# A change to a kernel

A Trainium2 kernel in Tile for eight cores. Each change is traced through the code before it is run; then its result is given, and at the end why.

## The inputs

From the reference program:

~~~python
kernel_name = 'mk_adaln_d1_jaxref_r8_0be8da'
~~~

The reference program's inputs, by name, type and shape, before any split over the cores:

~~~text
L0_attn_x: bfloat16 [8, 512, 128]
L0_attn_pre_norm_w: bfloat16 [128]
L0_attn_conv_w: bfloat16 [128, 1, 4]
L0_attn_conv_b: bfloat16 [128]
L0_attn_w_a: bfloat16 [128, 128]
L0_attn_w_i: bfloat16 [128, 128]
L0_attn_w_v: bfloat16 [128, 128]
L0_attn_out_proj_w: bfloat16 [128, 128]
L0_attn_decay_bias: bfloat16 [128]
L0_attn_ffn_norm_w: bfloat16 [128]
L0_attn_w_gate_up: bfloat16 [1024, 128]
L0_attn_w_down: bfloat16 [128, 512]
L0_ffn_gamma: bfloat16 [128]
L0_ffn_beta: bfloat16 [128]
L0_ffn_Wr: bfloat16 [128, 8]
L0_ffn_br: bfloat16 [8]
L0_ffn_W1: bfloat16 [8, 128, 512]
L0_ffn_b1: bfloat16 [8, 512]
L0_ffn_W2: bfloat16 [8, 512, 128]
L0_ffn_b2: bfloat16 [8, 128]
L0_c: bfloat16 [8, 128]
L0_wmod: bfloat16 [128, 768]
~~~

## The kernel

This version passes the check below.

~~~python
from contextlib import ExitStack
from concourse import mybir
from concourse.masks import make_identity
F32 = mybir.dt.float32
BF = mybir.dt.bfloat16
ALU = mybir.AluOpType
ACT = mybir.ActivationFunctionType
AX = mybir.AxisListType
ET = mybir.EngineType
ALL = ("core_a", "core_b", "hbm")
LNEXP = "natural_log_exp_and_others"
def input_shard_spec():
    return {"L0_attn_x": (ALL, None, None), "L0_c": (ALL, None)}
def kernel(tc, ins, outs):
    nc = tc.nc
    pe, act, dve, pool, sp = nc.tensor, nc.scalar, nc.vector, nc.gpsimd, nc.sync
    out = outs[0]
    g = lambda k: ins[k][(slice(None),) * len(ins[k].shape)]
    with ExitStack() as es:
        sb = es.enter_context(tc.sbuf_pool(name="sb", bufs=1))
        ps = es.enter_context(tc.psum_pool(name="ps", bufs=1))
        def S(shape, dt, name):
            return sb.tile(shape, dt, name=name)
        def bank(tag, bufs, shape=(128, 512), dt=F32):
            return ps.tile(list(shape), dt, name=tag, tag=tag, bufs=bufs)
        W = lambda: bank("w", 4)
        TR = lambda: bank("tr", 1, (128, 512), BF)
        HV = lambda t_, h: t_[:, 256 * h:256 * h + 256]
        es.enter_context(tc.manual_schedule(engines={ET.PE, ET.Activation, ET.DVE, ET.Pool, ET.SP}))
        def load(t_, src):
            sp.dma_start(out=t_, in_=src)
        def col(k):
            t_ = S([128, 1], BF, "c_" + k)
            src = g(k)
            load(t_[:], src.rearrange("a d -> d a") if len(src.shape) == 2 else src.rearrange("(d a) -> d a", a=1))
            return t_
        x_sb = S([128, 2, 2, 128], BF, "x_sb")
        xv = g("L0_attn_x")[0].rearrange("(h p j) d -> p h j d", p=128, j=2)
        load(x_sb[:, 0], xv[:, 0])
        cT = col("L0_c")
        load(x_sb[:, 1], xv[:, 1])
        wmod = S([128, 768], BF, "wmod")
        load(wmod[:, 0:256], g("L0_wmod")[:, 0:256])
        wq = S([128, 3, 128], BF, "wq")
        for i, k in enumerate(["L0_attn_w_v", "L0_attn_w_a", "L0_attn_w_i"]):
            load(wq[:, i, :], g(k))
        load(wmod[:, 256:768], g("L0_wmod")[:, 256:768])
        cw = S([128, 4], BF, "cw")
        load(cw[:], g("L0_attn_conv_w").rearrange("d a k -> d (a k)"))
        pnw = col("L0_attn_pre_norm_w")
        cvb = col("L0_attn_conv_b")
        dcb = col("L0_attn_decay_bias")
        wo = S([128, 128], BF, "wo")
        load(wo[:], g("L0_attn_out_proj_w"))
        wgu = S([128, 2, 4, 128], BF, "wgu")
        load(wgu[:], g("L0_attn_w_gate_up").rearrange("(h p c) d -> p h c d", h=2, c=4))
        fnw = col("L0_attn_ffn_norm_w")
        wd = S([128, 128, 4], BF, "wd")
        load(wd[:], g("L0_attn_w_down").rearrange("d (p c) -> d p c", c=4))
        w1 = S([128, 8, 128, 4], BF, "w1")
        w2 = S([128, 8, 4, 128], BF, "w2")
        b1 = S([128, 8, 4], BF, "b1")
        load(w2[:, 0:4], g("L0_ffn_W2")[0:4].rearrange("e (p c) h -> p e c h", c=4))
        load(b1[:], g("L0_ffn_b1").rearrange("e (p c) -> p e c", c=4))
        load(w2[:, 4:8], g("L0_ffn_W2")[4:8].rearrange("e (p c) h -> p e c h", c=4))
        b2 = S([8, 128], BF, "b2")
        load(b2[:], g("L0_ffn_b2"))
        load(w1[:, 0:4], g("L0_ffn_W1")[0:4].rearrange("e d (p c) -> d e p c", c=4))
        gam = col("L0_ffn_gamma")
        bet = col("L0_ffn_beta")
        wr = S([128, 8], BF, "wr")
        load(wr[:], g("L0_ffn_Wr"))
        br = S([1, 8], BF, "br")
        load(br[:], g("L0_ffn_br").rearrange("(a e) -> a e", a=1))
        load(w1[:, 4:8], g("L0_ffn_W1")[4:8].rearrange("e d (p c) -> d e p c", c=4))
        act.preload_act_table_set(LNEXP)
        om = S([128, 128], BF, "om")
        dve.memset(om[:], 1.0 / 128)
        junk = S([128, 512], BF, "junk")
        dve.memset(junk[:], 0.0)
        ident = S([128, 128], BF, "ident")
        make_identity(nc, ident[:])
        identf = S([128, 128], F32, "identf")
        pool.tensor_copy(identf[:], ident[:])
        eln = S([128, 1], F32, "eln")
        dve.memset(eln[:], 1e-5)
        erm = S([128, 1], F32, "erm")
        dve.memset(erm[:], 1e-6)
        hnT = S([128, 515], BF, "hnT")
        dve.memset(hnT[:, 0:3], 0.0)
        ones1 = S([1, 128], BF, "ones1")
        dve.memset(ones1[:], 1.0)
        ones8 = S([8, 8], F32, "ones8")
        dve.memset(ones8[:], 1.0)
        onesc = S([128, 256], F32, "onesc")
        pool.memset(onesc[:], 1.0)
        RBf = S([128, 8 * 33], BF, "RBf")
        pool.memset(RBf[:], 0.0)
        RB = RBf[:, 0:256].rearrange("p (e c q) -> p e c q", e=8, c=4)
        def warm(n, cols=256):
            t_ = bank("jk", 1)
            for _ in range(n):
                pe.matmul(t_[:, 0:cols], om[:], junk[:, 0:cols], start=True, stop=True)
        warm(12)
        xs = lambda h, j: x_sb[:, h, j, :]
        mv = S([128, 2, 2, 2], F32, "mv")
        st = S([128, 2, 2, 6], F32, "st")
        lnv = S([128, 2, 2], F32, "lnv")
        rs = S([128, 2, 2], F32, "rs")
        z = S([128, 2, 2, 128], F32, "z")
        ce_ = S([128, 1], F32, "ce_")
        sc_ = S([128, 1], BF, "sc_")
        mod = S([128, 6], F32, "mod")
        sa, ca, ga, sb_, cb, gb = [mod[:, i:i + 1] for i in range(6)]
        def stats(h):
            for j in range(2):
                dve.bn_stats(st[:, h, j, :], xs(h, j))
            for j in range(2):
                dve.bn_aggr(mv[:, h, j, :], st[:, h, j, :])
        def rstd(h):
            act.activation(lnv[:, h], mv[:, h, :, 1], ACT.Ln, bias=eln[:])
            act.activation(rs[:, h], lnv[:, h], ACT.Exp, scale=-0.5)
        hT = S([128, 512], F32, "hT")
        hb = S([128, 512], BF, "hb")
        sq = S([128, 512], BF, "sq")
        lnr = S([128, 512], F32, "lnr")
        R = S([128, 512], F32, "R")
        tj = lambda ap: ap.rearrange("d (p j) -> d j p", j=2)
        zps = [None, None]
        def znorm(h):
            for j in range(2):
                dve.tensor_scalar(z[:, h, j], xs(h, j), mv[:, h, j, 0:1], rs[:, h, j:j + 1], op0=ALU.subtract, op1=ALU.mult)
        def ztr(h):
            zps[h] = W()
            for j in range(2):
                pe.transpose(zps[h][:, j * 128:(j + 1) * 128], z[:, h, j], identf[:])
        def hmod(h):
            dve.tensor_scalar(tj(HV(hT, h)), zps[h][:, 0:256].rearrange("d (j p) -> d j p", j=2), ca, sa, op0=ALU.mult, op1=ALU.add)
        def rms(h, src, dst, eps, lnt, Rt):
            mp_ = W()
            pe.matmul(mp_[:, 0:256], om[:], HV(dst, h), start=True, stop=True)
            act.activation(HV(lnt, h), mp_[:, 0:256], ACT.Ln, bias=eps[:])
            act.activation(HV(Rt, h), HV(lnt, h), ACT.Exp, scale=-0.5)
        stats(0)
        act.activation(ce_[:], cT[:], ACT.Exp, scale=-1.0)
        rstd(0)
        dve.tensor_scalar(ce_[:], ce_[:], 1.0, None, op0=ALU.add)
        dve.bn_stats(st[:, 1, 0, :], xs(1, 0))
        dve.reciprocal(ce_[:], ce_[:])
        dve.bn_stats(st[:, 1, 1, :], xs(1, 1))
        dve.tensor_tensor(sc_[:], ce_[:], cT[:], op=ALU.mult)
        for j in range(2):
            dve.bn_aggr(mv[:, 1, j, :], st[:, 1, j, :])
        rstd(1)
        mp = W()
        mpb = bank("xo", 2)
        def modcol(i, o):
            one = i in (1, 4)
            pe.matmul(o, wmod[:, 128 * i:128 * i + 128], sc_[:], start=True, stop=not one)
            if one:
                pe.matmul(o, ones1[:], ones1[:, 0:1], start=False, stop=True)
        for i in range(2):
            modcol(i, mp[:, i:i + 1])
        znorm(0)
        warm(2)
        ztr(0)
        dve.tensor_copy(mod[:, 0:2], mp[:, 0:2])
        znorm(1)
        wqp = TR()
        for j in range(3):
            pe.transpose(wqp[:, j * 128:(j + 1) * 128], wq[:, j, :], ident[:])
        ztr(1)
        hmod(0)
        hmod(1)
        for i in range(2, 6):
            modcol(i, mpb[:, i:i + 1])
        warm(5)
        wqT = S([128, 3, 128], BF, "wqT")
        act.copy(wqT[:].rearrange("p a b -> p (a b)"), wqp[:, 0:384])
        act.activation(HV(sq, 0), HV(hT, 0), ACT.Square)
        act.activation(HV(sq, 1), HV(hT, 1), ACT.Square)
        mp_ = [W(), W()]
        for h in range(2):
            pe.matmul(mp_[h][:, 0:256], om[:], HV(sq, h), start=True, stop=True)
            warm(2)
        act.activation(HV(lnr, 0), mp_[0][:, 0:256], ACT.Ln, bias=erm[:])
        act.activation(HV(lnr, 1), mp_[1][:, 0:256], ACT.Ln, bias=erm[:])
        act.activation(HV(R, 0), HV(lnr, 0), ACT.Exp, scale=-0.5)
        act.activation(HV(R, 1), HV(lnr, 1), ACT.Exp, scale=-0.5)
        act.preload_act_table_set("sigmoid_and_others")
        scw = S([128, 4], F32, "scw")
        dve.tensor_tensor(scw[:], cw[:], pnw[:].to_broadcast([128, 4]), op=ALU.mult)
        wk = S([128, 4, 3, 128], BF, "wk")
        def taps(k):
            dve.tensor_scalar(wk[:, k].rearrange("p a b -> p (a b)"), wqT[:].rearrange("p a b -> p (a b)"), scw[:, k:k + 1], None, op0=ALU.mult)
        dve.tensor_copy(mod[:, 2:6], mpb[:, 2:6])
        for k in range(4):
            taps(k)
        woT = S([128, 3, 128], BF, "woT")
        wot0 = bank("tr", 1)
        pe.matmul(wot0[:, 0:128], wo[:], ident[:], start=True, stop=True)
        dve.tensor_copy(woT[:, 0], wot0[:, 0:128])
        bias = S([128, 3], F32, "bias")
        bp = W()
        for j in range(3):
            pe.matmul(bp[:, j:j + 1], wqT[:, j, :], cvb[:], start=True, stop=True)
        warm(3)
        for h in range(2):
            dve.tensor_tensor(hnT[:, 3 + 256 * h:259 + 256 * h], HV(hT, h), HV(R, h), op=ALU.mult)
        Cm = S([128, 128], BF, "Cm")
        pool.tensor_tensor(Cm[:], ident[:], om[:], op=ALU.subtract)
        for h in range(2):
            pool.tensor_copy(HV(hb, h), HV(hT, h))
        sgn = S([128, 2], F32, "sgn")
        m2 = mod[:, 2:6:3]
        pool.tensor_scalar(sgn[:], m2, 0.0, 2.0, op0=ALU.is_ge, op1=ALU.mult)
        pool.tensor_scalar(sgn[:], sgn[:], -1.0, None, op0=ALU.add)
        pool.tensor_tensor(m2, m2, sgn[:], op=ALU.mult)
        pool.tensor_scalar(m2, m2, 0.25, None, op0=ALU.max)
        pool.tensor_tensor(m2, m2, sgn[:], op=ALU.mult)
        gbc = S([128, 2, 128], BF, "gbc")
        gs = S([128, 2], F32, "gs")
        pool.tensor_copy(gs[:, 0:1], gb)
        pool.tensor_tensor(gs[:, 1:2], gb, sb_, op=ALU.mult)
        gc = S([128, 1], F32, "gc")
        pool.tensor_tensor(gc[:], gb, cb, op=ALU.mult)
        sbc = S([128, 1], BF, "sbc")
        pool.tensor_copy(sbc[:], sb_)
        fnwf = S([128, 1], F32, "fnwf")
        pool.tensor_copy(fnwf[:], fnw[:])
        gbe = S([128, 2], F32, "gbe")
        b1f = S([128, 8, 4], F32, "b1f")
        dga = S([128, 128], BF, "dga")
        dgaC = S([128, 128], BF, "dgaC")
        dve.tensor_copy(bias[:], bp[:, 0:3])
        dve.tensor_tensor(bias[:, 1:2], bias[:, 1:2], dcb[:], op=ALU.add)
        dve.tensor_scalar(dga[:], ident[:], ga, None, op0=ALU.mult)
        dve.tensor_scalar(dgaC[:], Cm[:], ga, None, op0=ALU.mult)
        dve.tensor_copy(gbc[:], gs[:].unsqueeze(2).to_broadcast([128, 2, 128]))
        a = S([128, 512], F32, "a")
        ig = S([128, 512], F32, "ig")
        vb = S([128, 512], F32, "vb")
        iv = S([128, 512], F32, "iv")
        a2 = S([128, 512], F32, "a2")
        def gate(h, j, q):
            for k in range(4):
                pe.matmul(q[:, 0:256], wk[:, k, j, :], hnT[:, k + 256 * h:k + 256 * h + 256], start=(k == 0), stop=(k == 3))
            return q
        qa0 = gate(0, 1, W())
        qa1 = gate(1, 1, W())
        qi0 = gate(0, 2, W())
        qv0 = gate(0, 0, bank("tr", 1))
        qi1 = gate(1, 2, W())
        qv1 = gate(1, 0, bank("tr", 1))
        dve.tensor_scalar(HV(vb, 0), qv0[:, 0:256], bias[:, 0:1], None, op0=ALU.add)
        gp = bank("xo", 2)
        pe.matmul(gp[:, 0:128], gbc[:, 0], ident[:], start=True, stop=True)
        pe.matmul(gp[:, 128:256], gbc[:, 1], ident[:], start=True, stop=True)
        pe.matmul(gp[:, 256:257], Cm[:], sbc[:], start=True, stop=True)
        wop = bank("xo", 2)
        pe.matmul(wop[:, 0:128], wo[:], dgaC[:], start=True, stop=True)
        pe.matmul(wop[:, 128:256], wo[:], dga[:], start=True, stop=True)
        gpa = S([128, 257], BF, "gpa")
        gbb, sgb = gpa[:, 0:128], gpa[0:1, 128:256]
        csb = S([128, 1], F32, "csb")
        act.activation(HV(a, 0), qa0[:, 0:256], ACT.Sigmoid, bias=bias[:, 1:2])
        act.activation(HV(a, 1), qa1[:, 0:256], ACT.Sigmoid, bias=bias[:, 1:2])
        act.activation(HV(ig, 0), qi0[:, 0:256], ACT.Sigmoid, bias=bias[:, 2:3])
        act.activation(HV(ig, 1), qi1[:, 0:256], ACT.Sigmoid, bias=bias[:, 2:3])
        act.copy(gpa[:], gp[:, 0:257])
        act.copy(csb[:], gp[:, 256:257])
        act.copy(woT[:, 1:3].rearrange("p a b -> p (a b)"), wop[:, 0:256])
        act.preload_act_table_set("sqrt_and_others")
        ac = S([128, 512], F32, "ac")
        cd = S([128, 512], F32, "cd")
        w = S([128, 512], F32, "w_")
        s_ = S([128, 512], F32, "s_")
        rec = S([128, 512], BF, "rec")
        def decay(h):
            dve.tensor_scalar(HV(ac, h), HV(a, h), 1e-10, None, op0=ALU.max)
            for n in range(4):
                c0 = 256 * h + 64 * n
                dve.tensor_tensor_scan(cd[:, c0:c0 + 64], ac[:, c0:c0 + 64], onesc[:, 0:64], 1e10, op0=ALU.mult, op1=ALU.mult)
        for h in range(2):
            pool.tensor_tensor(HV(a2, h), HV(a, h), HV(a, h), op=ALU.mult)
        decay(0)
        dve.tensor_scalar(HV(vb, 1), qv1[:, 0:256], bias[:, 0:1], None, op0=ALU.add)
        decay(1)
        for h in range(2):
            pool.tensor_tensor(HV(iv, h), HV(vb, h), HV(ig, h), op=ALU.mult)
        wguT = S([128, 2, 4, 128], BF, "wguT")
        wdT = S([128, 4, 128], BF, "wdT")
        wdTc = S([128, 4, 128], BF, "wdTc")
        xT = S([128, 512], BF, "xT")
        wgp = [ps.tile([128, 512], BF, name="w", tag="w", bufs=4), ps.tile([128, 512], BF, name="xo", tag="xo", bufs=2)]
        wdp = bank("tr", 1)
        wdp2 = bank("xo", 2)
        for hf in range(2):
            for c in range(4):
                pe.transpose(wgp[hf][:, c * 128:(c + 1) * 128], wgu[:, hf, c, :], ident[:])
        for c in range(4):
            pe.matmul(wdp[:, c * 128:(c + 1) * 128], wd[:, :, c], dgaC[:], start=True, stop=True)
        for c in range(4):
            pe.matmul(wdp2[:, c * 128:(c + 1) * 128], wd[:, :, c], dga[:], start=True, stop=True)
        xtp = ps.tile([128, 512], BF, name="w", tag="w", bufs=4)
        for h in range(2):
            for j in range(2):
                pe.transpose(xtp[:, 256 * h + 128 * j:256 * h + 128 * j + 128], xs(h, j), ident[:])
        warm(6)
        for h in range(2):
            act.activation(HV(w, h), HV(a2, h), ACT.Sqrt, scale=-1.0, bias=1.0)
        act.preload_act_table_set(LNEXP)
        act.copy(xT[:].rearrange("d (h p j) -> d h j p", h=2, j=2), xtp[:].rearrange("d (h j p) -> d h j p", h=2, j=2))
        for h in range(2):
            if h == 0:
                for h_ in range(2):
                    dve.scalar_tensor_tensor(HV(cd, h_), HV(cd, h_), 1.0, HV(iv, h_), op0=ALU.min, op1=ALU.mult)
            dve.scalar_tensor_tensor(HV(s_, h), HV(w, h), 1e-4, HV(cd, h), op0=ALU.max, op1=ALU.mult)
            if h == 0:
                dve.tensor_tensor_scan(HV(rec, 0), HV(ac, 0), HV(s_, 0), 0.0, op0=ALU.mult, op1=ALU.add)
        dve.tensor_tensor_scan(HV(rec, 1), HV(ac, 1), HV(s_, 1), rec[:, 255:256], op0=ALU.mult, op1=ALU.add)
        pool.tensor_copy(gbe[:, 0:1], gam[:])
        pool.tensor_copy(gbe[:, 1:2], bet[:])
        pool.tensor_copy(b1f[:], b1[:])
        Mcb = S([128, 128], BF, "Mcb")
        pool.tensor_scalar(RBf[:].rearrange("p (e k) -> p e k", k=33)[:, :, 0:32:8], b1[:], 0.0, None, op0=ALU.max)
        w2g = S([128, 8, 4, 128], BF, "w2g")
        for e in range(8):
            pool.tensor_tensor(w2g[:, e], w2[:, e], gbb.unsqueeze(1).to_broadcast([128, 4, 128]), op=ALU.mult)
        sq2 = S([128, 512], BF, "sq2")
        lnr2 = S([128, 512], F32, "lnr2")
        R2 = S([128, 512], F32, "R2")
        hn2T = S([128, 512], BF, "hn2T")
        x1s, xos = [], []
        for h in range(2):
            x1 = W()
            x1s.append(x1)
            pe.matmul(x1[:, 0:256], ident[:], HV(hb, h), start=True, stop=False)
            pe.matmul(x1[:, 0:256], woT[:, 0], HV(rec, h), start=False, stop=True)
            act.activation(HV(sq2, h), x1[:, 0:256], ACT.Square)
            warm(2)
            if h == 0:
                for h_ in range(2):
                    dve.tensor_scalar(wguT[:, h_].rearrange("p a b -> p (a b)"), wgp[h_][:], fnwf[:], None, op0=ALU.mult)
            rms(h, None, sq2, erm, lnr2, R2)
            warm(4)
            dve.tensor_tensor(HV(hn2T, h), x1[:, 0:256], HV(R2, h), op=ALU.mult)
            if h == 0:
                dve.tensor_copy(wdTc[:].rearrange("p a b -> p (a b)"), wdp[:])
            else:
                dve.tensor_copy(wdT[:].rearrange("p a b -> p (a b)"), wdp2[:])
        dgc = S([128, 128], BF, "dgc")
        dve.tensor_scalar(dgc[:], ident[:], gc[:], None, op0=ALU.mult)
        dve.tensor_scalar(Mcb[:], Cm[:], cb, None, op0=ALU.mult)
        act.preload_act_table_set("silu_and_others")
        av = S([128, 4, 512], BF, "av")
        ces = [(e, c) for e in range(8) for c in range(4)]
        tk = lambda ap, h, j: tj(HV(ap, h))[:, j, :]
        xcb = S([128, 512], BF, "xcb")
        sq3 = S([128, 512], BF, "sq3")
        lnr3 = S([128, 512], F32, "lnr3")
        R3 = S([128, 512], F32, "R3")
        zb = S([128, 512], BF, "zb")
        sq4 = S([128, 512], BF, "sq4")
        lnr4 = S([128, 512], F32, "lnr4")
        R4 = S([128, 512], F32, "R4")
        xh = S([128, 512], BF, "xh")
        xnT = S([128, 512], BF, "xnT")
        hc, hd, m3, m4 = xos, [None, None], [None, None], [None, None]
        def b2_sq3(h):
            dve.tensor_copy(HV(xcb, h), hc[h][:, 0:256])
            dve.tensor_tensor(HV(sq3, h), HV(xcb, h), HV(xcb, h), op=ALU.mult)
            m3[h] = W()
            pe.matmul(m3[h][:, 0:256], om[:], HV(sq3, h), start=True, stop=True)
        def b2_ln3(h):
            act.activation(HV(lnr3, h), m3[h][:, 0:256], ACT.Ln, bias=eln[:])
        def b2_exp3(h):
            act.activation(HV(R3, h), HV(lnr3, h), ACT.Exp, scale=-0.5)
            dve.tensor_tensor(HV(zb, h), hc[h][:, 0:256], HV(R3, h), op=ALU.mult)
            hd[h] = W()
            pe.matmul(hd[h][:, 0:256], Mcb[:], HV(zb, h), start=True, stop=True)
        def b2_sq4(h):
            act.activation(HV(sq4, h), hd[h][:, 0:256], ACT.Square, bias=csb[:])
            m4[h] = W()
            pe.matmul(m4[h][:, 0:256], om[:], HV(sq4, h), start=True, stop=True)
        def b2_ln4(h):
            act.activation(HV(lnr4, h), m4[h][:, 0:256], ACT.Ln, bias=eln[:])
        def b2_exp4(h):
            act.activation(HV(R4, h), HV(lnr4, h), ACT.Exp, scale=-0.5)
            dve.scalar_tensor_tensor(HV(xh, h), hd[h][:, 0:256], csb[:], HV(R4, h), op0=ALU.add, op1=ALU.mult)
        bs = [None]
        def bs_mm(h, lhs, rhs, stop=False):
            for j in range(2):
                t = 2 * h + j
                pe.matmul(bs[0][:, t * 128:(t + 1) * 128], lhs(j), rhs(j), start=False, stop=stop)
        def xo_pre(h):
            xo = bank("xo", 2)
            xos.append(xo)
            pe.matmul(xo[:, 0:256], dgaC[:], HV(hb, h), start=True, stop=False)
            pe.matmul(xo[:, 0:256], Cm[:], HV(xT, h), start=False, stop=False)
            pe.matmul(xo[:, 0:256], woT[:, 1], HV(rec, h), start=False, stop=False)
        def glu(h, c):
            gp = W()
            pe.matmul(gp[:, 0:256], wguT[:, 0, c, :], HV(hn2T, h), start=True, stop=True)
            pe.matmul(gp[:, 256:512], wguT[:, 1, c, :], HV(hn2T, h), start=True, stop=True)
            sl = sb.tile([128, 256], F32, name="sl", tag="sl", bufs=4)
            act.activation(sl[:], gp[:, 0:256], ACT.Silu)
            dve.tensor_tensor(HV(av[:, c], h), sl[:], gp[:, 256:512], op=ALU.mult)
        glu(0, 0)
        glu(0, 1)
        xo_pre(0)
        glu(0, 2)
        glu(0, 3)
        xo_pre(1)
        for c in range(4):
            glu(1, c)
        act.preload_act_table_set(LNEXP)
        cp = bank("tr", 1)
        def cemm(n):
            for _ in range(n):
                e, c = ces.pop(0)
                pe.matmul(cp[0:8, 0:128], RB[:, e, c, :], w2g[:, e, c, :], start=(e + c == 0), stop=(e == 7 and c == 3))
        def bs_av(h, c0, c1):
            for c in range(c0, c1):
                bs_mm(h, lambda j: tk(av[:, c], h, j), lambda j: wdT[:, c, :])
        for c in range(4):
            pe.matmul(xos[0][:, 0:256], wdTc[:, c, :], HV(av[:, c], 0), start=False, stop=(c == 3))
        for c in range(4):
            pe.matmul(xos[1][:, 0:256], wdTc[:, c, :], HV(av[:, c], 1), start=False, stop=(c == 3))
        cemm(2)
        b2_sq3(0)
        cemm(4)
        b2_sq3(1)
        b2_ln3(0)
        b2_ln3(1)
        cemm(18)
        b2_exp3(0)
        b2_exp3(1)
        ce = S([8, 128], F32, "ce")
        cb2 = S([8, 128], F32, "cb2")
        dd = S([8, 128], BF, "dd")
        cemm(4)
        b2_sq4(0)
        cemm(4)
        b2_sq4(1)
        dve.tensor_copy(ce[:], cp[0:8, 0:128])
        dve.tensor_tensor(cb2[:], b2[:], gbb[0:8, :], op=ALU.mult)
        dve.tensor_tensor(cb2[:], ce[:], cb2[:], op=ALU.add)
        b2_ln4(0)
        b2_ln4(1)
        tp = bank("tr", 1)
        pe.matmul(tp[0:8, 0:128], ones8[:], cb2[:], start=True, stop=True)
        dve.tensor_tensor(dd[:], tp[0:8, 0:128], ce[:], op=ALU.subtract)
        bs[0] = bank("jk", 1)
        pe.matmul(bs[0][:], om[:], junk[:], start=True, stop=False)
        for h in range(2):
            bs_mm(h, lambda j: ident[:], lambda j: xs(h, j))
            bs_mm(h, lambda j: tk(hb, h, j), lambda j: dga[:])
            bs_mm(h, lambda j: tk(rec, h, j), lambda j: woT[:, 2])
        bs_av(0, 0, 4)
        bs_av(1, 0, 2)
        b2_exp4(0)
        b2_exp4(1)
        for h in range(2):
            dve.tensor_scalar(HV(xnT, h), HV(xh, h), gbe[:, 0:1], gbe[:, 1:2], op0=ALU.mult, op1=ALU.add)
        def bs_rest():
            bs_av(1, 2, 4)
            for h in range(2):
                bs_mm(h, lambda j: tk(zb, h, j), lambda j: dgc[:])
                bs_mm(h, lambda j: ones1[:], lambda j: sgb)
        lg = S([128, 4, 8], F32, "lg")
        t8 = S([128, 4, 8], F32, "t8")
        G = S([128, 4, 8], F32, "G")
        mk = S([128, 4, 8], F32, "mk")
        sm = S([128, 4], F32, "sm")
        GT = S([8, 512], BF, "GT")
        bc = lambda ap: ap.to_broadcast([128, 4, 8])
        lp = bank("xo", 2)
        for h in range(2):
            for j in range(2):
                t = 2 * h + j
                pe.matmul(lp[:, t * 8:t * 8 + 8], tk(xnT, h, j), wr[:], start=True, stop=False)
                pe.matmul(lp[:, t * 8:t * 8 + 8], ones1[:], br[:], start=False, stop=True)
        def router(k):
            if k == 0:
                dve.tensor_copy(lg[:].rearrange("p a b -> p (a b)"), lp[:, 0:32])
                for t in range(4):
                    dve.max(t8[:, t], lg[:, t])
            elif k == 1:
                dve.tensor_tensor(mk[:], lg[:], bc(t8[:, :, 1:2]), op=ALU.is_ge)
                dve.tensor_tensor(lg[:], lg[:], bc(t8[:, :, 0:1]), op=ALU.subtract)
            elif k == 2:
                act.activation(G[:], lg[:], ACT.Exp)
            elif k == 3:
                dve.reduce_sum(sm[:], G[:], axis=AX.X)
                dve.reciprocal(sm[:], sm[:])
                dve.tensor_tensor(G[:], G[:], mk[:], op=ALU.mult)
                dve.tensor_tensor(G[:], G[:], bc(sm[:].unsqueeze(2)), op=ALU.mult)
        h1s = {}
        osb = S([128, 4, 128], BF, "osb")
        acc = S([128, 4, 128], F32, "acc")
        def cols(hs):
            return (0, 512) if len(hs) == 2 else (256 * hs[0], 256 * hs[0] + 256)
        def up_(e, hs, on_dve=(2,), after=None):
            lo, hi = cols(hs)
            h1 = sb.tile([128, 4, 512], BF, name="h1", tag="h1", bufs=4)
            for c in range(4):
                q = W()
                pe.matmul(q[:, 0:hi - lo], w1[:, e, :, c], xnT[:, lo:hi], start=True, stop=True)
                if c in on_dve:
                    dve.tensor_scalar(h1[:, c, lo:hi], q[:, 0:hi - lo], b1f[:, e, c:c + 1], 0.0, op0=ALU.add, op1=ALU.max)
                else:
                    act.activation(h1[:, c, lo:hi], q[:, 0:hi - lo], ACT.Relu, bias=b1f[:, e, c:c + 1])
                if after is not None:
                    after(c)
            h1s[e] = h1
        def down(e, hs):
            h1 = h1s[e]
            y = bank("xo", 2)
            for h in hs:
                for j in range(2):
                    t = 2 * h + j
                    for c in range(4):
                        pe.matmul(y[:, t * 128:(t + 1) * 128], tk(h1[:, c], h, j), w2g[:, e, c, :],
                                  start=(c == 0), stop=(c == 3))
            return y
        def gating(e, hs, y):
            for h in hs:
                for j in range(2):
                    t = 2 * h + j
                    dve.scalar_tensor_tensor((osb if e == 7 else acc)[:, t], y[:, t * 128:(t + 1) * 128], G[:, t, e:e + 1],
                                             acc[:, t], op0=ALU.mult, op1=ALU.add)
        H0, H1, HB = (0,), (1,), (0, 1)
        every = S([128, 2, 8, 256], BF, "every")
        def gtr():
            gtp = bank("tr", 1)
            for t in range(4):
                pe.transpose(gtp[0:8, t * 128:(t + 1) * 128], G[:, t, :], identf[:])
            act.copy(GT[:], gtp[0:8, :])
        def base():
            for h in range(2):
                bs_mm(h, lambda j: GT[:, (2 * h + j) * 128:(2 * h + j + 1) * 128], lambda j: dd[:])
            pe.matmul(bs[0][:], ones1[:], junk[0:1, :], start=False, stop=True)
            act.copy(acc[:].rearrange("p a b -> p (a b)"), bs[0][:])
        up_(0, HB, (1, 3), lambda c: router(0) if c == 1 else router(1) if c == 3 else None)
        bs_rest()
        up_(1, HB, (1, 3), lambda c: router(2) if c == 0 else router(3) if c == 1 else None)
        y0 = down(0, HB)
        up_(2, HB, (1, 3), lambda c: gtr() if c == 0 else None)
        base()
        y1 = down(1, HB)
        gating(0, HB, y0)
        up_(3, HB)
        gating(1, HB, y1)
        for e in (2, 3):
            y = down(e, HB)
            up_(e + 2, HB)
            gating(e, HB, y)
        y = down(4, HB)
        up_(6, HB)
        gating(4, HB, y)
        for e, h in ((5, H0), (6, H0), (7, H0), (5, H1), (6, H1), (7, H1)):
            y = down(e, h)
            if (e, h) == (5, H0):
                up_(7, HB)
            gating(e, h, y)
        with tc.collective(replica_groups=[list(range(8))], shared_outs=[every[:, 0], every[:, 1]], sems=2) as cc:
            for h in range(2):
                mine = osb[:, 2 * h:2 * h + 2].rearrange("p a b -> p (a b)")
                inc = cc.remote_dma_broadcast_einops(every[:, h], mine, remote_sem=cc.sems[h], repeat="R p f -> S p R f")
                cc.wait_inc(cc.sems[h], inc, acquire=[every[:, h]])
        for h in range(2):
            for r_ in range(0, 8, 4):
                sp.dma_start(out=out[r_:r_ + 4].rearrange("b (h p j) d -> p b h j d", h=2, j=2)[:, :, h],
                             in_=every[:, h, r_:r_ + 4, :].rearrange("p b (j d) -> p b j d", j=2))
~~~

## The check

Each version is built for the chip and then run in the instruction-level simulator with its race detector on. The run must end, and the outputs must be finite and agree with the reference within bounds. A version can fail by a data race, a semaphore race, a deadlock, NaN or inf, wrong values, a read of memory that it has not written, or a refusal by the build. The simulator fills memory that was never written with NaN and refuses most reads of bytes that still belong to an earlier tile. Tile gives a tile its slot at its first write; tiles of one tag take their slots in the order in which the code first writes them, while other ready work may be reordered; a deadlock over slots is found when the kernel is built.

## Change 1, to the kernel above

~~~diff
--- before.py
+++ after.py
@@ -239,25 +239,24 @@
         dve.tensor_copy(gbc[:], gs[:].unsqueeze(2).to_broadcast([128, 2, 128]))
         a = S([128, 512], F32, "a")
         ig = S([128, 512], F32, "ig")
-        vb = S([128, 512], F32, "vb")
         iv = S([128, 512], F32, "iv")
         a2 = S([128, 512], F32, "a2")
-        def gate(h, j, q):
+        def gate(h, j, q, c0=0):
             for k in range(4):
-                pe.matmul(q[:, 0:256], wk[:, k, j, :], hnT[:, k + 256 * h:k + 256 * h + 256], start=(k == 0), stop=(k == 3))
+                pe.matmul(q[:, c0:c0 + 256], wk[:, k, j, :], hnT[:, k + 256 * h:k + 256 * h + 256], start=(k == 0), stop=(k == 3))
             return q
         qa0 = gate(0, 1, W())
         qa1 = gate(1, 1, W())
         qi0 = gate(0, 2, W())
-        qv0 = gate(0, 0, bank("tr", 1))
         qi1 = gate(1, 2, W())
-        qv1 = gate(1, 0, bank("tr", 1))
-        dve.tensor_scalar(HV(vb, 0), qv0[:, 0:256], bias[:, 0:1], None, op0=ALU.add)
         gp = bank("xo", 2)
         pe.matmul(gp[:, 0:128], gbc[:, 0], ident[:], start=True, stop=True)
         pe.matmul(gp[:, 128:256], gbc[:, 1], ident[:], start=True, stop=True)
         pe.matmul(gp[:, 256:257], Cm[:], sbc[:], start=True, stop=True)
         wop = bank("xo", 2)
+        qv = bank("tr", 1)
+        for h in range(2):
+            gate(h, 0, qv, 256 * h)
         pe.matmul(wop[:, 0:128], wo[:], dgaC[:], start=True, stop=True)
         pe.matmul(wop[:, 128:256], wo[:], dga[:], start=True, stop=True)
         gpa = S([128, 257], BF, "gpa")
@@ -269,7 +268,6 @@
         act.activation(HV(ig, 1), qi1[:, 0:256], ACT.Sigmoid, bias=bias[:, 2:3])
         act.copy(gpa[:], gp[:, 0:257])
         act.copy(csb[:], gp[:, 256:257])
-        act.copy(woT[:, 1:3].rearrange("p a b -> p (a b)"), wop[:, 0:256])
         act.preload_act_table_set("sqrt_and_others")
         ac = S([128, 512], F32, "ac")
         cd = S([128, 512], F32, "cd")
@@ -277,24 +275,22 @@
         s_ = S([128, 512], F32, "s_")
         rec = S([128, 512], BF, "rec")
         def decay(h):
-            dve.tensor_scalar(HV(ac, h), HV(a, h), 1e-10, None, op0=ALU.max)
+            (pool if h else dve).tensor_scalar(HV(ac, h), HV(a, h), 1e-10, None, op0=ALU.max)
             for n in range(4):
                 c0 = 256 * h + 64 * n
                 dve.tensor_tensor_scan(cd[:, c0:c0 + 64], ac[:, c0:c0 + 64], onesc[:, 0:64], 1e10, op0=ALU.mult, op1=ALU.mult)
+        decay(0)
+        decay(1)
         for h in range(2):
             pool.tensor_tensor(HV(a2, h), HV(a, h), HV(a, h), op=ALU.mult)
-        decay(0)
-        dve.tensor_scalar(HV(vb, 1), qv1[:, 0:256], bias[:, 0:1], None, op0=ALU.add)
-        decay(1)
-        for h in range(2):
-            pool.tensor_tensor(HV(iv, h), HV(vb, h), HV(ig, h), op=ALU.mult)
+        dve.scalar_tensor_tensor(iv[:], qv[:], bias[:, 0:1], ig[:], op0=ALU.add, op1=ALU.mult)
         wguT = S([128, 2, 4, 128], BF, "wguT")
         wdT = S([128, 4, 128], BF, "wdT")
         wdTc = S([128, 4, 128], BF, "wdTc")
         xT = S([128, 512], BF, "xT")
         wgp = [ps.tile([128, 512], BF, name="w", tag="w", bufs=4), ps.tile([128, 512], BF, name="xo", tag="xo", bufs=2)]
         wdp = bank("tr", 1)
-        wdp2 = bank("xo", 2)
+        wdp2 = bank("jk", 1)
         for hf in range(2):
             for c in range(4):
                 pe.transpose(wgp[hf][:, c * 128:(c + 1) * 128], wgu[:, hf, c, :], ident[:])
@@ -306,18 +302,13 @@
         for h in range(2):
             for j in range(2):
                 pe.transpose(xtp[:, 256 * h + 128 * j:256 * h + 128 * j + 128], xs(h, j), ident[:])
-        warm(6)
         for h in range(2):
             act.activation(HV(w, h), HV(a2, h), ACT.Sqrt, scale=-1.0, bias=1.0)
         act.preload_act_table_set(LNEXP)
-        act.copy(xT[:].rearrange("d (h p j) -> d h j p", h=2, j=2), xtp[:].rearrange("d (h j p) -> d h j p", h=2, j=2))
-        for h in range(2):
-            if h == 0:
-                for h_ in range(2):
-                    dve.scalar_tensor_tensor(HV(cd, h_), HV(cd, h_), 1.0, HV(iv, h_), op0=ALU.min, op1=ALU.mult)
+        dve.scalar_tensor_tensor(cd[:], cd[:], 1.0, iv[:], op0=ALU.min, op1=ALU.mult)
+        for h in range(2):
             dve.scalar_tensor_tensor(HV(s_, h), HV(w, h), 1e-4, HV(cd, h), op0=ALU.max, op1=ALU.mult)
-            if h == 0:
-                dve.tensor_tensor_scan(HV(rec, 0), HV(ac, 0), HV(s_, 0), 0.0, op0=ALU.mult, op1=ALU.add)
+        dve.tensor_tensor_scan(HV(rec, 0), HV(ac, 0), HV(s_, 0), 0.0, op0=ALU.mult, op1=ALU.add)
         dve.tensor_tensor_scan(HV(rec, 1), HV(ac, 1), HV(s_, 1), rec[:, 255:256], op0=ALU.mult, op1=ALU.add)
         pool.tensor_copy(gbe[:, 0:1], gam[:])
         pool.tensor_copy(gbe[:, 1:2], bet[:])
@@ -338,6 +329,10 @@
             pe.matmul(x1[:, 0:256], ident[:], HV(hb, h), start=True, stop=False)
             pe.matmul(x1[:, 0:256], woT[:, 0], HV(rec, h), start=False, stop=True)
             act.activation(HV(sq2, h), x1[:, 0:256], ACT.Square)
+            if h == 0:
+                act.copy(xT[:].rearrange("d (h p j) -> d h j p", h=2, j=2), xtp[:].rearrange("d (h j p) -> d h j p", h=2, j=2))
+            else:
+                act.copy(woT[:, 1:3].rearrange("p a b -> p (a b)"), wop[:, 0:256])
             warm(2)
             if h == 0:
                 for h_ in range(2):
~~~

### Trace

1. Hunks in diff order.
 - `vb` is dropped. `gate` gains a column offset `c0`. Tiles `qv0` and `qv1` (tag "tr") become one `qv` written at columns 0 and 256, and the DVE add into `vb` disappears.
 - The act copy of `wop` into `woT[:, 1:3]` moves into the residual loop at h=1.
 - `decay(1)` does its clamp on pool. Both decays precede the `a2` products. One DVE `scalar_tensor_tensor` writes all of `iv` from `qv`.
 - `wdp2` moves from tag "xo" (2 slots) to tag "jk" (1 slot).
 - `warm(6)` goes. The `xT` copy moves into the residual loop at h=0. The min/multiply on `cd` becomes one full-width instruction.

2. Single bank for `qv`. The PE runs four matmuls into columns 0:256, with start on k=0, and then four into 256:512, again with start. Does the second start damage the first half? The Trainium skill's PSUM page says that a first matmul clears the written-bits over the whole 2 KiB bank and not the data. The first group is complete by then, and matmuls finish in program order, so its 256 columns stay intact. This closes.

3. Operands of the new `iv` line: `qv[:]` is fp32 PSUM [128,512], `bias[:, 0:1]` is a per-partition scalar, `ig[:]` is SBUF. Only one tensor input is from PSUM and the engine is DVE, so it is legal. `ig` has both halves written by the sigmoids. The value is (qv+bias)*ig, as before. The pool clamp reads `a` and writes `ac`, both SBUF, so pool may do it. No remaining line reads `vb`.

4. Tag "tr" (1 slot): wqp, wot0, qv, wdp, cp, tp, gtp. `qv` needs `wot0` gone, and its copy into `woT[:, 0]` stands earlier on DVE. `wdp` needs `qv` gone, which follows the `iv` instruction; that waits on the sigmoids for `ig`, whose inputs qi0 and qi1 the PE issued earlier. `decay(1)` ahead of it on DVE waits on pool for `ac`, and pool waits only on `a`. No cycle arises.

5. Tag "xo" (2 slots): mpb, gp, wop, wgp[1], then xo0, xo1. `wop` takes the slot of `mpb`, freed by the `mod[:, 2:6]` copy. `wgp[1]` takes the slot of `gp`, freed after the `gpa` and `csb` copies on act. These follow the sigmoids, and no act line there waits on `wgp[1]`. `wop` now lives until its act copy at h=1. The next "xo" tile is xo0, first written in `xo_pre(0)`, after the loop on the PE. The act copy at h=1 follows Square of x1(1), which the PE has issued before `xo_pre`. `woT[:, 1]` is first read in `xo_pre` and `woT[:, 2]` later in the bs phase, both after that copy. This closes.

6. Tag "w" (4 slots): qa0, qa1, qi0, qi1, wgp[0], xtp, x1(0), mp(0), x1(1), mp(1). `xtp` now lives until the act copy after Square at h=0. mp(1) needs a fifth-back tile: x1(1) and mp(1) can take the slots of wgp[0], freed by the `wguT` instructions on DVE at h=0, and of xtp, freed on act at h=0. Neither release depends on a later PE line. `xT` is first read in `xo_pre`. This closes.

7. Tag "jk" (1 slot). The sequence of first writes near the change is: the tile of `warm(3)`, then `wdp2`, then the tile of `warm(2)` at h=0, the tile of `warm(4)`, those of h=1, and finally `bs[0]`. `wdp2` is written by four matmuls `pe.matmul(wdp2[:, c * 128:(c + 1) * 128], wd[:, :, c], dga[:]...`. The `warm(3)` tile has only PE accesses and is free by then, so `wdp2` obtains the bank.
 Its only reader is `dve.tensor_copy(wdT[:].rearrange("p a b -> p (a b)"), wdp2[:])`, in the `else` branch of `if h == 0`, which runs at h=1. Which PE line needs the bank before that?

8. PE order in the loop, with `manual_schedule` naming PE, Activation, DVE, Pool and SP:
 - h=0: x1(0) two matmuls; `warm(2)`, a fresh `bank("jk", 1)` tile whose first write needs the one slot; the mean matmul of `rms`; `warm(4)`.
 - h=1: x1(1) two matmuls; `warm(2)`; and so on.
 DVE order: `wguT` twice, hn2T(0), the copy of `wdp` into `wdTc`, then hn2T(1), then the copy of `wdp2`.

9. Does the first `warm(2)` ever get its slot? It needs `wdp2` released, so the `wdT` copy must be done. On DVE that copy stands behind hn2T(0) and hn2T(1). hn2T(0) already needs `R2` of h=0, which needs `pe.matmul(mp_[:, 0:256], om[:], HV(dst, h)...)`, and that matmul stands behind `warm(2)` on the PE. hn2T(1) needs x1(1), also behind `warm(2)`. Thus PE waits for DVE and DVE waits for PE.

10. Could reordering break the ring? The `wdT` copy needs only `wdp2`, so an automatic scheduler could lift it earlier. But the manual schedule names DVE and PE, so both keep the printed order. In the passing code `wdp2` sat on "xo", and `warm` tiles had nothing but PE accesses, so the bank returned at once; the first "xo" tile after `wdp2` came only after the loop. The printed lines hold no earlier read or release of `wdp2`.

11. Remaining places: full-width `cd` needs both halves of `iv` and both scans, which stand earlier on DVE. The scan of `rec` for h=1 still follows h=0. No wrong value appears there.

12. Weighing: the arithmetic changes and the "tr", "xo" and "w" lifetimes close. The "jk" slot forms a ring between `warm(2)` at h=0 and the `wdT` copy at h=1, on every schedule that keeps the given engine order, and is met at build time before any value is computed. The forecast is a deadlock over the single "jk" slot.

Verdict before the run: it deadlocks (chance of passing: 4 in 100).

### Result

The version deadlocked.

~~~text
concourse.bass_interp.DeadlockException: Deadlock detected!
Tile jk_450 (needed by I-451, InstMatmult from kernel.py::103) is waiting for a slot of tag 'jk' (without tag= or offset=, a tile's tag is its name) of pool 'ps' (bufs=1); all of that tag's slots are held by jk_397.
If the tiles on a line above must be live at the same time, raise bufs= for their tag or give some of them another tag.
Core 0, ins I-452, InstMatmult from kernel.py::103 deadlocked waiting for instruction I-451, InstMatmult from kernel.py::103 to start in instruction I-452
Core 0, ins I-456, InstMatmult from kernel.py::141 deadlocked waiting for instruction I-452, InstMatmult from kernel.py::103 to start in instruction I-456
Core 0, ins I-457, InstActivation from kernel.py::142 deadlocked waiting for instruction I-456, InstMatmult from kernel.py::141 to complete in instruction I-457
Core 0, ins I-458, InstActivation from kernel.py::143 deadlocked waiting for instruction I-457, InstActivation from kernel.py::142 to complete in instruction I-458
Core 0, ins I-460, InstMatmult from kernel.py::103 deadlocked waiting for instruction I-451, InstMatmult from kernel.py::103 to start in instruction I-460
Core 0, ins I-460, InstMatmult from kernel.py::103 deadlocked waiting for instruction I-456, InstMatmult from kernel.py::141 to start in instruction I-460
Core 0, ins I-462, InstMatmult from kernel.py::103 deadlocked waiting for instruction I-451, InstMatmult from concourse/ker
~~~

## Trying a fix

Step 9 found this ring. jk_450 fits the tile of the h=0 warm(2), and its holder jk_397 is likely wdp2. I-451 and I-452 are matmuls of kernel.py::103, I-456 is a matmul of kernel.py::141. The wdT copy must run ahead of hn2T(0) on DVE.

~~~diff
--- before.py
+++ after.py
@@ -323,4 +323,5 @@
         R2 = S([128, 512], F32, "R2")
         hn2T = S([128, 512], BF, "hn2T")
+        dve.tensor_copy(wdT[:].rearrange("p a b -> p (a b)"), wdp2[:])
         x1s, xos = [], []
         for h in range(2):
@@ -343,6 +344,4 @@
             if h == 0:
                 dve.tensor_copy(wdTc[:].rearrange("p a b -> p (a b)"), wdp[:])
-            else:
-                dve.tensor_copy(wdT[:].rearrange("p a b -> p (a b)"), wdp2[:])
         dgc = S([128, 128], BF, "dgc")
         dve.tensor_scalar(dgc[:], ident[:], gc[:], None, op0=ALU.mult)
~~~

Before the loop the wdT copy waits only for the wdp2 matmuls and the scans of rec, none of which needs the h=0 warm(2), so the one jk slot returns. The tr tile wdp is still read at h=0, before cp; wop and xtp are read before their slots are needed again. The copy writes the same 512 columns. A second fault hidden by the deadlock stays possible, but the recount shows none. Chance of passing: 91 in 100.

The patched version passed the check.

The pass bears out the ring and the holder `wdp2`, which the first text left as likely. The patch cures the fault for the check; it was not run on a chip. "must run ahead of hn2T(0)" is too strong, since taking `wdp2` off tag "jk" would also break this ring. Given up: the h=0 `warm(2)`, and the mean matmul behind it, now wait for both `rec` scans and the `wdT` copy. Beside the `wguT` copies is another place.

## Why change 1 failed

The deciding rule is Tile's: a slot stays held until every access of its tile is done, and `manual_schedule` keeps each named engine in the printed order. Before the change `wdp2` was an "xo" tile, and the next "xo" tile came after the loop. Tag "jk" then held only `warm` tiles, which have PE accesses alone, until `bs[0]`.

On a chip. The build stops while the instructions are being ordered, so no program exists and nothing reaches a chip.

The trace in hindsight. Steps 7 to 10 decided it and hold: the slot order, the late reader, and the DVE line that waits on the PE.
Step 6, "mp(1) needs a fifth-back tile": xtp is the fourth back; xtp, x1(0), mp(0), x1(1) precede mp(1).
Step 11, "both scans": `decay` issues four scans per half, eight in all.
Step 4, "pool waits only on `a`": the clamp also stands behind earlier Pool lines such as `pool.tensor_tensor(gc[:], gb, cb, op=ALU.mult)`, which read `mod`; no ring follows.
The patched version keeps the lines that steps 2 to 6 trace for values and for the other tags, and its pass agrees with their conclusions.

To carry over. When a tile is moved to another tag, find all of its accesses and the later first write that will need its slot; with one slot, that is the first write of the tag's next tile. Check that none of these accesses waits, through data or through the order of an engine, for that write or for work behind it.
